# A change to a kernel

A Trainium2 kernel in raw Bass. Each change is traced through the code before it is run; then its result is given, and at the end why.

## The inputs

From the reference program:

~~~python
kernel_name = 'mk_xattn_ffn_d4_seqx_r4_22c72f'
~~~

The reference program's inputs, by name, type and shape:

~~~text
x: float32 [8, 256, 256]
ctx_768: float32 [8, 256, 192]
mask_BxS2_bf1: bool [8, 256]
L0_xattn_Wq: float32 [256, 256]
L0_xattn_Wk: float32 [192, 256]
L0_xattn_Wv: float32 [192, 256]
L0_xattn_Wo: float32 [256, 256]
L0_ffn_Wr: float32 [256, 8]
L0_ffn_W1: float32 [8, 256, 1024]
L0_ffn_W2: float32 [8, 1024, 256]
L1_xattn_Wv: float32 [128, 256]
L1_xattn_bv: float32 [128]
L1_xattn_Wt: float32 [128, 192]
L1_xattn_bt: float32 [128]
L1_ffn_wqkv: float32 [2, 256, 1536]
L1_ffn_q_scale: float32 [2, 64]
L1_ffn_k_scale: float32 [2, 64]
L1_ffn_wo: float32 [2, 512, 256]
L1_ffn_ln_g: float32 [2, 256]
L1_ffn_ln_b: float32 [2, 256]
L1_ffn_w1: float32 [2, 256, 1364]
L1_ffn_b1: float32 [2, 1364]
L1_ffn_w2: float32 [2, 682, 256]
L1_ffn_b2: float32 [2, 256]
L2_xattn_Wq: float32 [256, 256]
L2_xattn_bq: float32 [256]
L2_xattn_Wk: float32 [192, 256]
L2_xattn_bk: float32 [256]
L2_xattn_Wv: float32 [192, 256]
L2_xattn_bv: float32 [256]
L2_xattn_Wo: float32 [256, 256]
L2_xattn_bo: float32 [256]
L2_xattn_scale: float32 [1]
L2_ffn_Wg: float32 [256, 8]
L2_ffn_W1: float32 [8, 256, 1024]
L2_ffn_b1: float32 [8, 1024]
L2_ffn_W2: float32 [8, 1024, 256]
L2_ffn_b2: float32 [8, 256]
L2_ffn_Ws1: float32 [256, 1024]
L2_ffn_bs1: float32 [1024]
L2_ffn_Ws2: float32 [1024, 256]
L2_ffn_bs2: float32 [256]
L3_xattn_Wq: float32 [256, 256]
L3_xattn_Wk: float32 [192, 256]
L3_xattn_Wv: float32 [192, 256]
L3_xattn_Wo: float32 [256, 256]
L3_xattn_bo: float32 [256]
L3_ffn_router_weight: float32 [16, 256]
L3_ffn_router_bias: float32 [16]
L3_ffn_w_gate: float32 [16, 128, 256]
L3_ffn_w_up: float32 [16, 128, 256]
L3_ffn_w_down: float32 [16, 256, 128]
~~~

## The kernel

This version passes the check below. Parts that the changes do not touch are left out, as marked.

~~~python
from contextlib import ExitStack
import numpy as np
import concourse.bass as bass
from concourse import mybir
F32 = mybir.dt.float32
BF16 = mybir.dt.bfloat16
F32R = mybir.dt.float32r
U8, U32, I32 = mybir.dt.uint8, mybir.dt.uint32, mybir.dt.int32
ALU = mybir.AluOpType
ACT = mybir.ActivationFunctionType
AX_X = mybir.AxisListType.X
ds = bass.ds
P = 128
B, S, D = 8, 256, 256
# ... lines 15 to 24 left out
HEADS, HD, SLOT = 16, 16, 32
# ... lines 26 to 31 left out
DEPTH, LH, LD, WIN = 2, 8, 64, 128
# ... lines 33 to 38 left out
qk_put v_proj v_put scored max_put max_turned q_topped scored_T exped weighed summed o_normed o_turned o_put y_done
# ... lines 40 to 83 left out
        self.ps = ctx.enter_context(nc.psum_tensor("ps", [P, 8, 512], F32))
# ... lines 85 to 135 left out
        diff, scaled, both, square = self.diff[at], self.scaled[at], self.sum[at], self.square[at]
# ... lines 137 to 293 left out
                return nc.scalar.activation(dst, src, ACT.Identity, scale=affine[:, 0, k:k + 1], bias=affine[:, 1, k:k + 1])
            for t in range(NT):
                act.wait_ge(*turned(t + 1))
                put_half(c.xT[:, 0, t * P:(t + 1) * P], c.ps[:, t % RING, 0:P], 0)
                n = P - t % 2
                put_half(c.xT[:, 1, t * P + 1:t * P + 1 + n], c.ps[:, t % RING, P:P + n], 1).then_inc(put.sem, 1)
            act.wait_ge(*first_made(1))
            put_half(c.xT[:, 1].rearrange("p (b s) -> p b s", s=S)[:, :, 0], c.ps[:, F_BANK, 0:B], 1)
    stepped.spent(count[0])
    for sgn, n in ((halves, 1), (shifted, 1), (variance, len(NORM_GROUPS)), (powered, len(NORM_GROUPS)),
                   (raised, len(NORM_GROUPS)), (raised_put, len(NORM_GROUPS)), (normed, NT), (turned, NT), (put, NT),
                   (first_set, 1), (first_made, 1)):
        sgn.spent(n)
def xattn_phase(c, tag, masked=False, scale=0.25, biased=False, scale_in=False):
    nc, ctx, dram = c.nc, ExitStack(), c.dram
    names = ("weights_in", "mask_step", "k_proj", "k_put", "k_rest_put", "q_proj", "q_put", "q_rest_put", "dve_step",
             "variance", "powered", "normed", "turned", "xT_put", "v_proj", "v_put", "scored", "max_put",
             "max_turned", "q_topped", "scored_T", "exped", "weighed", "o_put", "o_turned", "inverted", "o_normed",
             "on_turned", "on_put", "y_done", "y_added", "bias_added")
    (loaded, mstep, k_proj, k_put, k_rest, q_proj, q_put, q_rest, stepped, variance, powered, normed, turned, x_put, v_proj, v_put, scored, max_put, max_turned, topped, scored_T, exped, weighed, o_put, o_turned, inverted, o_normed, on_turned, on_put, y_done, y_added, bias_added) = (
        c.sig(n) for n in names)
    k_sent, q_sent, rows_set = c.sig("keys_sent"), c.sig("queries_sent"), c.sig("rows_set")
    k_in = [c.sig("first_keys_in"), c.sig("second_keys_in"), c.sig("third_keys_in")]
    q_in = [c.sig("even_queries_in"), c.sig("odd_queries_in")]
# ... lines 318 to 324 stand in the diff
    ROWS_M = 3 * HD + masked
    MAX_AT = ROWS_M
    ROWS_S = ROWS_M + 1
    K_LOADS = 6 + 2 * masked
    with ctx:
        def sb(name, shape, dt=F32):
            return c.sb("xa_" + name, shape, dt, ctx)
        wq, wk, wv, wo = (sb(n, [P, KD, D]) for n in ("wq", "wk", "wv", "wo"))
        qcol = sb("qcol", [P, KD]) if scale_in else None
        qscale = sb("qscale", [P, 1]) if scale_in else None
        bo = sb("bo", [P, 1, D]) if biased else None
        khl, qhl = sb("khl", [P, 2, KD, S], F32R), sb("qhl", [P, 2, KD, S], F32R)
        ks, qs = sb("ks", [P, K_BUFS, PAIRS, S], F32R), sb("qs", [P, Q_BUFS, PAIRS, S], F32R)
        xs = sb("row", [P, 4, D])
        rstd, var = sb("rstd", [P, NT]), sb("var", [P, NT])
        moments = Moments(c, sb, [P, NT])
        mean = moments.mean
        consts = sb("consts", [1, 2, S])
        va = sb("v", [P, 2, 2, HEADS, SLOT])
        mx, mxT = sb("mx", [P, 2, 2, P]), sb("mxT", [P, 2, S], F32R)
        ot, on, onT = sb("ot", [P, 2, CH, S]), sb("on", [P, 2, D]), sb("onT", [P, KD, S])
        rec = sb("rec", [P, 2, HEADS])
        pT = c.xn[:].rearrange("p a d -> p (a d)").rearrange("p (h k q) -> p h k q", h=SLOTS, k=2)
        if masked:
# ... lines 349 to 375 left out
        def _(sp):
# ... lines 377 to 393 left out
            def stack_keys(b):
                sp.wait_ge(*k_sent(16 * b + 16))
                if b >= K_BUFS:
                    sp.wait_ge(*scored_T(HEADS * (b - K_BUFS + 1)))
                parts = dram["x_keys"][b].rearrange("(a g j r) t -> a j r g t", a=2, g=PAIRS, j=2)
                for j in range(2):
                    for n, part in enumerate((0, 0, 1)):
                        at = 64 * j + HD * n
                        sp.dma_start(ks[at:at + HD, b % K_BUFS].bitcast(F32), parts[part, j]
                                     ).then_inc(k_in[b % 3].sem, 16)
                    if masked:
                        at = 64 * j + 3 * HD
                        sp.dma_start(ks[at:at + 1, b % K_BUFS].bitcast(F32),
                                     mbias[:, b * S:(b + 1) * S].bitcast(F32).unsqueeze(1).to_broadcast([1, PAIRS, S])
                                     ).then_inc(k_in[b % 3].sem, 16)
            def stack_queries(b):
                sp.wait_ge(*q_sent(16 * b + 16))
                if b >= Q_BUFS:
                    sp.wait_ge(*scored_T(HEADS * (b - Q_BUFS + 1)))
                parts = dram["x_queries"][b].rearrange("(a g j r) t -> a j r g t", a=2, g=PAIRS, j=2)
                for j in range(2):
                    for n, part in enumerate((0, 1, 0)):
                        at = 64 * j + HD * n
                        sp.dma_start(qs[at:at + HD, b % Q_BUFS].bitcast(F32), parts[part, j]
                                     ).then_inc(q_in[b % 2].sem, 16)
            if masked:
                sp.wait_ge(*mstep(MSTEPS))
            send_keys(0)
            stack_keys(0)
            send_queries(0)
            stack_queries(0)
            send_keys(1)
            stack_keys(1)
            send_queries(1)
            stack_queries(1)
            send_keys(2)
            stack_keys(2)
            for b in range(B):
                if b + 2 < B:
                    send_queries(b + 2)
                    stack_queries(b + 2)
                if b + 3 < B:
                    send_keys(b + 3)
                    stack_keys(b + 3)
        @block.tensor
        def _(pe):
            def turn_rows(b):
                pe.wait_ge(*normed(b + 1))
                if b < 3:
                    pe.wait_ge(*k_rest(b + 1))
                else:
                    pe.wait_ge(*v_put(b - 1))
                for k in range(KD):
                    for t in range(2):
                        ins = nc.tensor.transpose(c.ps[:, W_BANK, k * S + t * P:k * S + (t + 1) * P],
                                                  xs[:, 2 * (b % 2) + t, k * P:(k + 1) * P], c.ident[:])
                ins.then_inc(turned.sem, 1)
            def project_keys(b):
                pe.wait_ge(*q_rest(b))
                if b == 2:
                    pe.wait_ge(*v_put(1))
                for ch in range(KD):
                    for k in range(KD):
                        ins = nc.tensor.matmul(c.ps[:, W_BANK, ch * S:(ch + 1) * S], wk[:, k, ch * P:(ch + 1) * P],
                                               c.ctxT[:, k, b * S:(b + 1) * S], start=(k == 0), stop=(k == KD - 1))
                ins.then_inc(k_proj.sem, 1)
            def project_queries(b):
                pe.wait_ge(*x_put(b + 1))
                for ch in range(KD):
                    for k in range(KD):
                        ins = nc.tensor.matmul(c.ps[:, W_BANK, ch * S:(ch + 1) * S], wq[:, k, ch * P:(ch + 1) * P],
                                               c.xT[:, k, b * S:(b + 1) * S], start=(k == 0), stop=(k == KD - 1))
                ins.then_inc(q_proj.sem, 1)
            def project_values(b):
                if b:
                    pe.wait_ge(*k_rest(min(b + 3, B)))
                pe.wait_ge(*q_rest(min(b + 2, B)))
                pe.wait_ge(*v_put(b))
                for kt in range(2):
                    at = b * S + kt * P
                    for k in range(KD):
                        ins = nc.tensor.matmul(c.ps[:, W_BANK, kt * D:(kt + 1) * D], c.ctxT[:, k, at:at + P],
                                               wv[:, k], start=(k == 0), stop=(k == KD - 1))
                ins.then_inc(v_proj.sem, 1)
            def score(b, h, qt):
                r, n = 64 * (h % 2), h // 2
                ins = nc.tensor.matmul(c.ps[:, M_BANK + h % 2, qt * S:(qt + 1) * S],
                                       qs[r:r + ROWS_M, b % Q_BUFS, n, qt * P:(qt + 1) * P],
                                       ks[r:r + ROWS_M, b % K_BUFS, n], start=True, stop=True)
                if qt:
                    ins.then_inc(scored.sem, 1)
            def score_T(b, n, h, kt):
                r = 64 * (h % 2)
                ins = nc.tensor.matmul(c.ps[:, S_BANK + (HEADS * b + n) % 3, kt * S:(kt + 1) * S],
                                       ks[r:r + ROWS_S, b % K_BUFS, h // 2, kt * P:(kt + 1) * P],
# ... lines 489 to 509 stand in the diff
                    pe.wait_ge(*y_added(b - 1))
                else:
                    pe.wait_ge(*o_normed(2 * b - 2))
                for qt in range(2):
                    ins = nc.tensor.transpose(c.ps[:, Y_BANK, qt * P:(qt + 1) * P], mx[:, half, qt], c.ident[:])
                ins.then_inc(max_turned.sem, 1)
            def weigh(b, ch):
                pe.wait_ge(*exped(HEADS * b + HPCH * (ch + 1)))
                pe.wait_ge(*o_put(CH * b + ch))
                if ch == 0:
                    pe.wait_ge(*v_put(b + 1))
                for kt in range(2):
                    for j in range(HPCH):
                        h = ch * HPCH + j
                        ins = nc.tensor.matmul(c.ps[j * SLOT:(j + 1) * SLOT, O_BANK, 0:S], va[:, b % 2, kt, h],
                                               pT[:, h % SLOTS, kt], start=(kt == 0), stop=(kt == 1),
                                               tile_position=(0, j * SLOT))
                ins.then_inc(weighed.sem, 1)
            def turn_out(b, qt):
                pe.wait_ge(*o_put(CH * b + CH))
                if qt:
                    pe.wait_ge(*o_normed(2 * b + 1))
                else:
                    pe.wait_ge(*(topped(2 * b + 4) if b + 1 < B else y_added(b)))
                for ch in range(CH):
                    ins = nc.tensor.transpose(c.ps[:, Y_BANK, ch * P:(ch + 1) * P],
                                              ot[:, b % 2, ch, qt * P:(qt + 1) * P], c.ident[:])
                ins.then_inc(o_turned.sem, 1)
            def turn_back(b):
                pe.wait_ge(*o_normed(2 * b + 2))
                pe.wait_ge(*topped(min(2 * b + 5, 2 * B)))
                for k in range(KD):
                    for qt in range(2):
                        ins = nc.tensor.transpose(c.ps[:, Y_BANK, k * S + qt * P:k * S + (qt + 1) * P],
                                                  on[:, qt, k * P:(k + 1) * P], c.ident[:])
                ins.then_inc(on_turned.sem, 1)
            def output(b):
                pe.wait_ge(*on_put(b + 1))
                for qt in range(2):
                    for k in range(KD):
                        ins = nc.tensor.matmul(c.ps[:, Y_BANK, qt * D:(qt + 1) * D], onT[:, k, qt * P:(qt + 1) * P],
                                               wo[:, k], start=(k == 0), stop=(k == KD - 1))
                ins.then_inc(y_done.sem, 1)
            pe.wait_ge(*loaded(16 * n_loads))
            pe.wait_ge(*mstep(MSTEPS))
            project_keys(0)
            turn_rows(0)
            project_queries(0)
            project_keys(1)
# ... lines 559 to 604 stand in the diff
            turn_back(B - 1)
            output(B - 1)
        @block.scalar
        def _(act):
            bank = c.ps[:, W_BANK].rearrange("p (c t) -> p c t", c=KD)
            def put_rows(b):
                act.wait_ge(*turned(b + 1))
                nc.scalar.copy(c.xT[:, :, b * S:(b + 1) * S], bank).then_inc(x_put.sem, 1)
            def lead_keys(b):
                act.wait_ge(*k_proj(b + 1))
                act.wait_ge(*k_sent(16 * b))
                if masked:
                    ins = nc.scalar.activation(khl[:, 0], bank, ACT.Identity, scale=anyk[:, b:b + 1])
                else:
                    ins = nc.scalar.copy(khl[:, 0], bank)
                ins.then_inc(k_put.sem, 1)
            def lead_queries(b):
                act.wait_ge(*q_proj(b + 1))
                act.wait_ge(*q_sent(16 * b))
                if scale_in:
                    for ch in range(KD):
                        ins = nc.scalar.activation(qhl[:, 0, ch], bank[:, ch], ACT.Identity, bias=qcol[:, ch:ch + 1])
                else:
                    ins = nc.scalar.copy(qhl[:, 0], bank)
                ins.then_inc(q_put.sem, 1)
            def put_values(b):
                act.wait_ge(*v_proj(b + 1))
                act.wait_ge(*weighed(CH * (b - 1)))
                nc.scalar.copy(va[:, b % 2, :, :, 0:HD],
                               c.ps[:, W_BANK].rearrange("p (k h d) -> p k h d", k=2, h=HEADS)).then_inc(v_put.sem, 1)
            def put_maxima(b, half):
                act.wait_ge(*max_turned(2 * b + half + 1))
                act.wait_ge(*max_in[half](32 * b))
                nc.scalar.copy(mxT[0:HALF, half], c.ps[0:HALF, Y_BANK, 0:S]).then_inc(topped.sem, 1)
            def send_maxima(b, half):
                act.wait_ge(*topped(2 * b + half + 1))
                act.dma_start(dram["x_maxima"][b, half], mxT[0:HALF, half].bitcast(F32)
                              ).then_inc(max_sent[half].sem, 16)
            def top_queries(b, half):
                act.wait_ge(*max_sent[half](16 * b + 16))
                for j in range(2):
                    at = 64 * j + MAX_AT
                    act.dma_start(qs[at:at + 1, b % Q_BUFS, 4 * half:4 * half + 4].bitcast(F32),
                                  dram["x_maxima"][b:b + 1, half, 4 * j:4 * j + 4]).then_inc(max_in[half].sem, 16)
            def weights(b, n):
                h = n ^ 1
                act.wait_ge(*scored_T(HEADS * b + n + 1))
                act.wait_ge(*weighed(CH * b + h // HPCH - 1))
                nc.scalar.activation(pT[:, h % SLOTS].rearrange("p k q -> p (k q)"),
                                     c.ps[:, S_BANK + (HEADS * b + n) % 3], ACT.Exp).then_inc(exped.sem, 1)
            def put_o(b, ch):
                act.wait_ge(*weighed(CH * b + ch + 1))
                if ch == 0:
                    act.wait_ge(*o_turned(2 * b - 2))
                nc.scalar.copy(ot[:, b % 2, ch], c.ps[:, O_BANK, 0:S]).then_inc(o_put.sem, 1)
            def put_back(b):
                act.wait_ge(*on_turned(b + 1))
                act.wait_ge(*y_done(b))
                nc.scalar.copy(onT[:].rearrange("p k q -> p (k q)"), c.ps[:, Y_BANK]).then_inc(on_put.sem, 1)
            act.wait_ge(*consts_set(1))
            for j in range(2):
                at = 64 * j + MAX_AT
                act.dma_start(ks[at:at + 1].bitcast(F32).rearrange("p n g s -> p (n g) s"),
                              consts[:, 0:1].to_broadcast([1, K_BUFS * PAIRS, S])).then_inc(rows_set.sem, 16)
                if masked:
                    act.dma_start(qs[at - 1:at].bitcast(F32).rearrange("p n g s -> p (n g) s"),
                                  consts[:, 1:2].to_broadcast([1, Q_BUFS * PAIRS, S])).then_inc(rows_set.sem, 16)
            act.wait_ge(*mstep(MSTEPS))
            lead_keys(0)
            put_rows(0)
            lead_queries(0)
            lead_keys(1)
            put_rows(1)
            lead_queries(1)
            put_values(0)
            put_maxima(0, 0)
# ... lines 681 to 718 stand in the diff
            for half in range(2):
                act.wait_ge(*max_in[half](32 * B))
        @block.vector
        def _(dve):
            bank = c.ps[:, W_BANK].rearrange("p (c t) -> p c t", c=KD)
            chain = Steps(stepped)
            def find_moments(n):
                lo, hi = GROUPS[n]
                if masked:
                    for t in range(lo, hi):
                        ins = tile_stats(c, t)
                    chain.link(dve, ins)
                st, at = c.stats[:, lo:hi], (slice(None), slice(lo, hi))
                chain.link(dve, moments.join(dve, chain, at, (st[:, :, 0, 1], st[:, :, 1, 1]),
                                             (st[:, :, 0, 2], st[:, :, 1, 2]), D // 4, mean[at], moments.total[at]))
                nc.vector.tensor_scalar(var[at], moments.total[at], 1.0 / D, EPS, ALU.mult, ALU.add
                                        ).then_inc(variance.sem, 1)
                count[0] = chain.n
            def normalise_rows(b):
                dve.wait_ge(*powered(1 if 2 * b < GROUPS[0][1] else 2))
                dve.wait_ge(*turned(b - 1))
                for t in range(2):
                    n = 2 * b + t
                    ins = nc.vector.tensor_scalar(xs[:, 2 * (b % 2) + t], c.x[:, n], mean[:, n:n + 1],
                                                  rstd[:, n:n + 1], ALU.subtract, ALU.mult)
# ... lines 744 to 762 left out
            def rest_keys(b):
                dve.wait_ge(*k_put(b + 1))
                if masked:
                    ins = nc.vector.scalar_tensor_tensor(khl[:, 1], bank, anyk[:, b:b + 1], khl[:, 0].bitcast(F32),
                                                         ALU.mult, ALU.subtract)
                else:
                    ins = nc.vector.tensor_tensor(khl[:, 1], bank, khl[:, 0].bitcast(F32), ALU.subtract)
                ins.then_inc(k_rest.sem, 1)
            def rest_queries(b):
                dve.wait_ge(*q_put(b + 1))
                if scale_in:
                    for ch in range(KD):
                        ins = nc.vector.scalar_tensor_tensor(qhl[:, 1, ch], bank[:, ch], qcol[:, ch:ch + 1],
                                                             qhl[:, 0, ch].bitcast(F32), ALU.add, ALU.subtract)
                else:
                    ins = nc.vector.tensor_tensor(qhl[:, 1], bank, qhl[:, 0].bitcast(F32), ALU.subtract)
                ins.then_inc(q_rest.sem, 1)
            def maximum(b, h):
                half, col = h // HALF, 4 * (h % 2) + h % HALF // 2
                dve.wait_ge(*scored(HEADS * b + h + 1))
                if h % HALF == 0:
                    dve.wait_ge(*max_turned(2 * (b - 1) + half + 1))
                nc.vector.tensor_reduce(mx[:, half, :, col],
                                        c.ps[:, M_BANK + h % 2].rearrange("p (t n) -> p t n", t=2), AX_X, ALU.max
                                        ).then_inc(max_put.sem, 1)
            def normalise_out(b, qt):
                dve.wait_ge(*o_turned(2 * b + qt + 1))
                if qt == 0:
                    dve.wait_ge(*on_turned(b))
                heads = c.ps[:, Y_BANK].rearrange("p (h s) -> p h s", h=HEADS)
                nc.vector.reciprocal(rec[:, qt], heads[:, :, HD]).then_inc(inverted.sem, 1)
                dve.wait_ge(*inverted(2 * b + qt + 1))
                nc.vector.tensor_tensor(on[:, qt].rearrange("p (h d) -> p h d", h=HEADS), heads[:, :, 0:HD],
                                        rec[:, qt].unsqueeze(2).to_broadcast([P, HEADS, HD]), ALU.mult
                                        ).then_inc(o_normed.sem, 1)
            def add(b):
                dve.wait_ge(*y_done(b + 1))
                if biased:
                    dve.wait_ge(*bias_added(b + 1))
                xb = c.x[:, 2 * b:2 * b + 2].rearrange("p t d -> p (t d)")
                nc.vector.tensor_tensor(xb, xb, c.ps[:, Y_BANK], ALU.add).then_inc(y_added.sem, 1)
            def measure(b):
                dve.wait_ge(*y_added(b + 1))
                for t in range(2):
                    tile_stats(c, 2 * b + t)
            normalise_rows(0)
            rest_keys(0)
            normalise_rows(1)
            rest_queries(0)
            rest_keys(1)
            find_moments(1)
            rest_queries(1)
            for h in range(HEADS):
                maximum(0, h)
                if h == 11:
                    normalise_rows(2)
# ... lines 819 to 840 stand in the diff
            add(B - 1)
            measure(B - 1)
    loaded.spent(16 * n_loads)
    rows_set.spent(16 * 2 * (1 + masked))
    consts_set.spent(1)
    stepped.spent(count[0])
    for sgn in (variance, powered):
        sgn.spent(len(GROUPS))
    mstep.spent(MSTEPS)
    if biased:
        bias_added.spent(B)
    for sgn in (k_sent, q_sent):
        sgn.spent(16 * B)
    for n in range(3):
        k_in[n].spent(16 * K_LOADS * len(range(n, B, 3)))
    for par in range(2):
        q_in[par].spent(16 * 6 * (B // 2))
        max_sent[par].spent(16 * B)
        max_in[par].spent(32 * B)
    for sgn, n in ((k_proj, 1), (k_put, 1), (k_rest, 1), (q_proj, 1), (q_put, 1), (q_rest, 1),
                   (normed, 1), (turned, 1), (x_put, 1), (v_proj, 1), (v_put, 1), (scored, HEADS),
                   (max_put, HEADS), (max_turned, 2), (topped, 2), (scored_T, HEADS), (exped, HEADS), (weighed, CH),
                   (o_put, CH), (o_turned, 2), (inverted, 2), (o_normed, 2), (on_turned, 1), (on_put, 1), (y_done, 1),
                   (y_added, 1)):
# ... lines 865 to 887 left out
def softmax_router(c, tag, top, weights, slots, rows_back, firsts, passed=None, shared=None):
    nc, ctx = c.nc, ExitStack()
    loaded, made, copied, step_s = c.sig("weights_in"), c.sig("logits"), c.sig("logitsT_put"), c.sig("dve_step")
    shifted, exped, chosen, counted = c.sig("shifted"), c.sig("exped"), c.sig("chosen"), c.sig("counted")
    with ctx:
# ... lines 893 to 899 left out
        before, run = sb("before", [P, 2, NT, E]), sb("run", [P, NT, E])
# ... lines 901 to 928 left out
        def _(act):
# ... lines 930 to 933 left out
            nc.scalar.activation(pr[:].rearrange("p t e -> p (t e)"), v[:].rearrange("p t e -> p (t e)"),
                                 ACT.Exp).then_inc(exped.sem, 1)
# ... lines 936 to 938 left out
        def _(dve):
# ... lines 940 to 947 left out
            dve.wait_ge(*exped(1))
# ... lines 949 to 991 left out
            for n in range(top):
# ... lines 993 to 995 left out
                step.link(dve, nc.vector.tensor_reduce(weights[:, n], gt[:, :, 1], AX_X, ALU.add))
# ... lines 997 to 1000 left out
            if top == 2:
                step.link(dve, nc.vector.tensor_tensor(s[:], weights[:, 0], weights[:, 1], ALU.add))
                step.link(dve, nc.vector.tensor_scalar(s[:], s[:], 1e-9, None, ALU.add))
                step.link(dve, nc.vector.reciprocal(s[:], s[:]))
                step.link(dve, nc.vector.tensor_tensor(weights[:], weights[:],
# ... lines 1006 to 1013 left out
    for sgn in (shifted, exped, chosen, counted):
# ... lines 1015 to 1145 left out
def expert_phases(c, tag):
# ... lines 1147 to 1154 left out
    with ctx:
        weights = c.sb("weights", [P, top, NT], ctx=ctx)
# ... lines 1157 to 1164 left out
        softmax_router(c, tag, top, weights, slots, rows_back, firsts, passed, shared)
# ... lines 1166 to 1180 left out
        def experts(eng, body, after=None, pairs=(0, E // 2)):
# ... lines 1182 to 1240 left out
        def _(dve):
# ... lines 1242 to 1252 left out
            for t in range(NT):
# ... lines 1254 to 1256 left out
                for n in range(top):
# ... lines 1258 to 1260 left out
                    nc.vector.scalar_tensor_tensor(xt, got, weights[:, n, t:t + 1], xt, ALU.mult, ALU.add
# ... lines 1262 to 1285 left out
def grouped_router(c, cw, x_lead, x_less, first):
    nc, ctx = c.nc, ExitStack()
    loaded, made, copied, step_s = c.sig("weights_in"), c.sig("logits"), c.sig("logitsT_put"), c.sig("dve_step")
    scored, lead_put, rest_put = c.sig("exped"), c.sig("x_lead_put"), c.sig("x_rest_put")
    n, per = E3, E3 // NGRP3
    with ctx:
# ... lines 1292 to 1295 left out
        score, choice, hot = sb("score", [P, NT, n]), sb("choice", [P, NT, n]), sb("hot", [P, NT, n])
# ... lines 1297 to 1314 left out
        def _(act):
# ... lines 1316 to 1319 left out
            nc.scalar.activation(score[:].rearrange("p t e -> p (t e)"), c.ps[:, 2, 0:NT * n], ACT.Sigmoid
# ... lines 1321 to 1335 left out
        def _(dve):
# ... lines 1337 to 1339 left out
            step.link(dve, nc.vector.tensor_tensor(choice[:], score[:], bias[:].to_broadcast([P, NT, n]), ALU.add))
# ... lines 1341 to 1366 left out
            step.link(dve, nc.vector.tensor_tensor(hot[:], hot[:], score[:], ALU.mult))
# ... lines 1368 to 1381 left out
def grouped_experts(c):
# ... lines 1383 to 1389 left out
    with ctx:
# ... lines 1391 to 1432 left out
        def following(step, e, par, g, more):
            if g + 1 < NG:
                step(e, par, g + 1)
            elif more:
# ... lines 1437 to 1597 left out
def local_projections(c, d, z, qT, kT, v, t1, t2, wqkv, w_in, fetch):
# ... lines 1599 to 1604 left out
    HALF = LD // 2
    with ctx:
# ... lines 1607 to 1620 left out
        def rotate(engine, eng, step, tt, side):
            a = t1[:, tt, side].rearrange("p (h d) -> p h d", h=LH)
            b = t2[:, tt, side].rearrange("p (h d) -> p h d", h=LH)
            for lo, hi in ((0, HALF), (HALF, LD)):
                src = a[:, :, HALF - lo:HALF - lo + HALF]
                step.mark(engine.tensor_tensor(
                    b[:, :, lo:hi], src, tab[:, side, 1, tt, lo:hi].unsqueeze(1).to_broadcast([P, LH, HALF]), ALU.mult))
# ... lines 1628 to 1651 left out
        def _(pe):
            def turn_rows(i, bank_read):
                pe.wait_ge(*z_staged(i + 1))
                pe.wait_ge(*bank_read)
                for k in range(KD):
                    for tt in range(2):
                        ins = nc.tensor.transpose(c.ps[:, 6, k * S + tt * P:k * S + (tt + 1) * P],
                                                  zst[:, tt, k * P:(k + 1) * P], c.ident[:])
                ins.then_inc(h_turned.sem, 1)
# ... lines 1661 to 1682 left out
            turn_rows(0, h_put(0))
# ... lines 1684 to 1686 left out
            turn_rows(1, h_put(1))
            with pe.Fori(1, B - 1) as i:
# ... lines 1689 to 1691 left out
                turn_rows(i + 1, qk_put(4 * i - 2))
# ... lines 1693 to 1700 left out
        def _(act):
            def put_rows(i):
                act.wait_ge(*h_turned(i + 1))
                act.wait_ge(*qkv_done(2 * i))
                nc.scalar.copy(hs[:, 0, :], c.ps[:, 6, 0:S])
                nc.scalar.copy(hs[:, 1, 1:S], c.ps[:, 6, S:2 * S - 1]).then_inc(h_put.sem, 1)
            def take(i, tt, between=None):
# ... lines 1708 to 1711 left out
                if between is not None:
                    put_rows(between)
# ... lines 1714 to 1721 left out
            put_rows(0)
# ... lines 1723 to 1736 left out
        def _(dve):
            dve.wait_ge(*loaded(32))
            step = Steps(pair_s)
            for side in range(2):
# ... lines 1741 to 1743 left out
                for lo, hi in ((0, HALF), (HALF, LD)):
                    step.mark(nc.vector.tensor_tensor(
                        tab[:, side, 1, :, lo:hi], rope[:, side, 1, :, lo:hi],
                        g[:, HALF - lo:HALF - lo + HALF].unsqueeze(1).to_broadcast([P, 2, HALF]), ALU.mult))
# ... lines 1748 to 1774 left out
def local_weighing(c, d, z, zstats, qT, kT, v, wo, mask, w, w_in):
    nc, ctx, dram = c.nc, ExitStack(), c.dram
    names = ("output_weights_in", "dve_pair", "q_staged", "v_staged", "scored", "max_put", "max_negated", "exped", "inverted",
             "p_normed", "p_turned", "p_put", "weighed", "o_put", "y_done", "y_added")
    (loaded, pair_s, q_staged, v_staged, scored, topped, negated, exped, inverted, p_normed, p_turned, p_put,
# ... lines 1780 to 1782 left out
    with ctx:
# ... lines 1784 to 1793 left out
        def ahead(step, by, i, h, more):
            if h + by < LH:
                step(i, h + by)
            elif more:
# ... lines 1798 to 1813 left out
        def _(pe):
            pe.wait_ge(*pair_s(2))
            def score(i, h):
                r, hc = LD * (h % 2), h // 2
                pe.wait_ge(*q_staged(HC * i + hc + 1))
                pe.wait_ge(*exped(LH * i + h + 1 - AHEAD))
                bank = c.ps[:, 1 + h % AHEAD, :]
                nc.tensor.matmul(bank[:, 0:3 * WIN], identb[:], maskb[:], start=True, stop=False)
                nc.tensor.matmul(bank[:, 0:WIN], qst[r:r + LD, hc, 0:WIN], kst[r:r + LD, hc, 0:WIN],
                                 start=False, stop=False)
                nc.tensor.matmul(bank[:, WIN:3 * WIN], qst[r:r + LD, hc, WIN:S], kst[r:r + LD, hc, :],
                                 start=False, stop=True).then_inc(scored.sem, 1)
# ... lines 1826 to 1832 left out
            def weigh(i, hc):
                pe.wait_ge(*p_put(LH * i + 2 * hc + 2))
                if hc == 0:
                    pe.wait_ge(*v_staged(i + 1))
                    pe.wait_ge(*o_put(2 * i))
                    pe.wait_ge(*added(2 * i))
                for kt, lo in ((0, 0), (1, WIN)):
                    for j in range(2):
                        h = 2 * hc + j
                        out = c.ps[j * LD:(j + 1) * LD, 5 + hc // 2, hc % 2 * S + lo:(hc % 2 + 1) * S]
                        ins = nc.tensor.matmul(out, vst[:, kt, h * LD:(h + 1) * LD],
                                               pT[:, j, 2 * kt * WIN:(2 + kt) * WIN], start=(kt == 0), stop=(kt == 1),
                                               tile_position=(0, j * LD))
                ins.then_inc(weighed.sem, 1)
# ... lines 1847 to 1853 left out
            def head(i, h, more=True, pair=None):
                ahead(score, AHEAD, i, h, more)
                if pair:
                    weigh(*pair)
                turn(i, h)
            def sequence(i, more):
# ... lines 1860 to 1864 left out
                else:
                    weigh(i, LH // 2 - 1)
                output(i)
            for h in range(AHEAD):
                score(0, h)
# ... lines 1870 to 1875 left out
        def _(act):
            def weights(i, h):
                act.wait_ge(*negated(LH * i + h + 1))
                act.wait_ge(*p_turned(LH * i + h + 1 - AHEAD))
                for n, (lo, hi) in enumerate(SPLIT):
                    ins = nc.scalar.activation(pr[:, h % AHEAD, lo:hi], c.ps[:, 1 + h % AHEAD, lo:hi], ACT.Exp,
                                               bias=nm[:, h, n:n + 1], accum_out=rs[:, h, n:n + 1])
                ins.then_inc(exped.sem, 1)
# ... lines 1884 to 1887 left out
            def put_o(i, n):
                act.wait_ge(*weighed(LH // 2 * i + 2 * n + 2))
                act.wait_ge(*y_done(i))
                nc.scalar.copy(ot[:, 2 * n:2 * n + 2].rearrange("p c s -> p (c s)"), c.ps[:, 5 + n, :]
                               ).then_inc(o_put.sem, 1)
            def head(i, h, more=True):
                put(i, h)
                ahead(weights, AHEAD - 2, i, h, more)
            def sequence(i, more):
                for h in range(2, LH):
                    head(i, h, more)
                    if h == LH // 2 + 1:
                        put_o(i, 0)
                put_o(i, 1)
# ... lines 1902 to 1904 left out
            for h in range(AHEAD - 2):
                weights(0, h)
# ... lines 1907 to 1912 left out
        def _(dve):
# ... lines 1914 to 1918 left out
            def maximum(i, h):
                dve.wait_ge(*scored(LH * i + h + 1))
                for n, (lo, hi) in enumerate(SPLIT):
                    ins = nc.vector.tensor_reduce(mx[:, h, n:n + 1], c.ps[:, 1 + h % AHEAD, lo:hi], AX_X, ALU.max)
                ins.then_inc(topped.sem, 1)
                dve.wait_ge(*topped(LH * i + h + 1))
                nc.vector.tensor_scalar(nm[:, h], mx[:, h], -1.0, None, ALU.mult).then_inc(negated.sem, 1)
            def norm(i, h):
                n = LH * i + h + 1
                dve.wait_ge(*exped(n))
# ... lines 1929 to 1934 left out
            def head(i, h, more=True):
                norm(i, h)
                ahead(maximum, AHEAD - 1, i, h, more)
# ... lines 1938 to 1953 left out
            for h in range(AHEAD - 1):
                maximum(0, h)
# ... lines 1956 to 1962 left out
    for sgn, n in ((q_staged, HC), (v_staged, 1), (scored, LH), (topped, LH), (negated, LH), (exped, LH),
# ... lines 1964 to 2240 left out
def kernel(**inputs):
# ... lines 2242 to 2255 left out
    dram["x_maxima"] = nc.dram_tensor("x_maxima", (B, 2, HEADS // 2, S), _mybir.dt.float32, kind="Internal").ap()
# ... lines 2257 to 2259 left out
~~~

## The check

Each version is built for the chip and then run in the instruction-level simulator with its race detector on. The run must end, and the outputs must be finite and agree with the reference within bounds. A version can fail by a data race, a semaphore race, a deadlock, NaN or inf, wrong values, a read of memory that it has not written, or a refusal by the build. The simulator fills memory that was never written with NaN and refuses most reads of bytes that still belong to an earlier tile.

## Change 1, to the kernel above

~~~diff
--- before.py
+++ after.py
@@ -318,7 +318,7 @@
     max_sent = [c.sig("lower_max_sent"), c.sig("upper_max_sent")]
     max_in = [c.sig("lower_max_in"), c.sig("upper_max_in")]
     PAIRS, HALF, CH, HPCH, SLOTS = HEADS // 2, HEADS // 2, 4, 4, 8
-    K_BUFS, Q_BUFS = 4, 3
+    K_BUFS, Q_BUFS, STEPS = 4, 3, HEADS // 2
     GROUPS = ((0, 4), (4, NT))
     consts_set = c.sig("consts_set")
     count = [0]
@@ -489,21 +489,22 @@
                                        qs[r:r + ROWS_S, b % Q_BUFS, h // 2], start=True, stop=True)
                 if kt:
                     ins.then_inc(scored_T.sem, 1)
-            def step(b, n):
-                if b + 1 < B:
-                    if n == 0:
-                        pe.wait_ge(*k_in[(b + 1) % 3](16 * K_LOADS * ((b + 1) // 3 + 1)))
-                        pe.wait_ge(*q_in[(b + 1) % 2](16 * 6 * ((b + 1) // 2 + 1)))
-                    pe.wait_ge(*max_put(HEADS * (b + 1) + n - 1))
-                if b >= 0:
-                    if n % HALF == 0:
-                        pe.wait_ge(*max_in[n // HALF](32 * b + 32))
-                    pe.wait_ge(*exped(HEADS * b + n - 2))
-                for t in range(2):
+            def step(b, k):
+                for n in (2 * k, 2 * k + 1):
                     if b + 1 < B:
-                        score(b + 1, n, t)
+                        if n == 0:
+                            pe.wait_ge(*k_in[(b + 1) % 3](16 * K_LOADS * ((b + 1) // 3 + 1)))
+                            pe.wait_ge(*q_in[(b + 1) % 2](16 * 6 * ((b + 1) // 2 + 1)))
+                        pe.wait_ge(*max_put(HEADS * (b + 1) + n - 1))
                     if b >= 0:
-                        score_T(b, n, n ^ 1, t)
+                        if n % HALF == 0:
+                            pe.wait_ge(*max_in[n // HALF](32 * b + 32))
+                        pe.wait_ge(*exped(HEADS * b + n - 2))
+                    for t in range(2):
+                        if b + 1 < B:
+                            score(b + 1, n, t)
+                        if b >= 0:
+                            score_T(b, n, n ^ 1, t)
             def turn_maxima(b, half):
                 pe.wait_ge(*max_put(HEADS * b + HALF * (half + 1)))
                 if half:
@@ -559,46 +560,49 @@
             turn_rows(1)
             project_queries(1)
             pe.wait_ge(*rows_set(16 * 2 * (1 + masked)))
-            for n in range(HEADS):
-                step(-1, n)
-                if n == 4:
+            for k in range(STEPS):
+                step(-1, k)
+                if k == 2:
                     project_values(0)
-                elif n == HALF:
+                elif k == 4:
                     turn_maxima(0, 0)
-                elif n == 11:
+                elif k == 5:
                     project_keys(2)
+                elif k == 7:
+                    turn_rows(2)
             for b in range(B):
-                for n in range(HEADS):
-                    step(b, n)
-                    if n == 0 and b + 2 < B:
-                        turn_rows(b + 2)
-                    elif n == 1:
+                for k in range(STEPS):
+                    step(b, k)
+                    if k == 0:
                         turn_maxima(b, 1)
-                    elif n == 2 and b:
-                        weigh(b - 1, CH - 1)
-                    elif n == 4:
-                        if b + 2 < B:
-                            project_queries(b + 2)
+                        if b:
+                            weigh(b - 1, CH - 1)
+                    elif k == 1 and b + 2 < B:
+                        project_queries(b + 2)
+                    elif k == 2:
                         if b:
                             turn_out(b - 1, 0)
-                    elif n == 5:
                         weigh(b, 0)
-                    elif n == 6 and b:
-                        turn_out(b - 1, 1)
-                    elif n == 7 and b + 3 < B:
-                        project_keys(b + 3)
-                    elif n == 9:
+                    elif k == 3:
+                        if b + 3 < B:
+                            project_keys(b + 3)
+                        if b:
+                            turn_out(b - 1, 1)
+                    elif k == 4:
+                        weigh(b, 1)
                         if b + 1 < B:
                             turn_maxima(b + 1, 0)
-                        weigh(b, 1)
-                    elif n == 10 and b:
-                        turn_back(b - 1)
-                    elif n == 11 and b + 1 < B:
-                        project_values(b + 1)
-                    elif n == 12 and b:
+                    elif k == 5:
+                        if b + 1 < B:
+                            project_values(b + 1)
+                        if b:
+                            turn_back(b - 1)
+                    elif k == 6 and b:
                         output(b - 1)
-                    elif n == 13:
+                    elif k == 7:
                         weigh(b, 2)
+                        if b + 3 < B:
+                            turn_rows(b + 3)
             weigh(B - 1, CH - 1)
             turn_out(B - 1, 0)
             turn_out(B - 1, 1)
@@ -681,38 +685,37 @@
             send_maxima(0, 0)
             top_queries(0, 0)
             lead_keys(2)
+            put_rows(2)
             for b in range(B):
-                for n in range(HEADS):
-                    weights(b, n)
-                    if n == 1:
+                for k in range(STEPS):
+                    if k == 6 and b:
+                        put_back(b - 1)
+                    weights(b, 2 * k)
+                    weights(b, 2 * k + 1)
+                    if k == 0:
                         put_maxima(b, 1)
-                    elif n == 2:
                         send_maxima(b, 1)
-                        if b + 2 < B:
-                            put_rows(b + 2)
-                    elif n == 3 and b:
-                        put_o(b - 1, CH - 1)
-                    elif n == 4:
+                        if b:
+                            put_o(b - 1, CH - 1)
+                    elif k == 1 and b + 2 < B:
+                        lead_queries(b + 2)
+                    elif k == 2:
                         top_queries(b, 1)
-                        if b + 2 < B:
-                            lead_queries(b + 2)
-                    elif n == 6:
                         put_o(b, 0)
-                    elif n == 8 and b + 3 < B:
+                    elif k == 3 and b + 3 < B:
                         lead_keys(b + 3)
-                    elif n == 9 and b + 1 < B:
-                        put_maxima(b + 1, 0)
-                    elif n == 10:
+                    elif k == 4:
                         if b + 1 < B:
+                            put_maxima(b + 1, 0)
                             send_maxima(b + 1, 0)
                         put_o(b, 1)
-                    elif n == 11:
-                        if b:
-                            put_back(b - 1)
-                    elif n == 12 and b + 1 < B:
+                    elif k == 5 and b + 1 < B:
+                        put_values(b + 1)
+                    elif k == 6 and b + 1 < B:
                         top_queries(b + 1, 0)
-                        put_values(b + 1)
-                    elif n == 14:
+                    elif k == 7:
+                        if b + 3 < B:
+                            put_rows(b + 3)
                         put_o(b, 2)
             put_o(B - 1, CH - 1)
             put_back(B - 1)
@@ -819,22 +822,24 @@
                 elif h == 13:
                     rest_keys(2)
             for b in range(B):
-                for n in range(HEADS):
+                for k in range(STEPS):
                     if b + 1 < B:
-                        maximum(b + 1, n)
-                    if n == 5 and b:
+                        maximum(b + 1, 2 * k)
+                        maximum(b + 1, 2 * k + 1)
+                    if k == 1 and b + 2 < B:
+                        rest_queries(b + 2)
+                    elif k == 2 and b:
                         normalise_out(b - 1, 0)
-                    elif n == 6 and b + 2 < B:
-                        rest_queries(b + 2)
-                    elif n == 7 and b:
-                        normalise_out(b - 1, 1)
-                    elif n == 9 and b + 3 < B:
-                        rest_keys(b + 3)
-                    elif n == 11 and b + 3 < B:
+                    elif k == 3:
+                        if b + 3 < B:
+                            rest_keys(b + 3)
+                        if b:
+                            normalise_out(b - 1, 1)
+                    elif k == 5 and b + 3 < B:
                         normalise_rows(b + 3)
-                    elif n == 13 and b:
+                    elif k == 6 and b:
                         add(b - 1)
-                    elif n == 15 and b:
+                    elif k == 7 and b:
                         measure(b - 1)
             normalise_out(B - 1, 0)
             normalise_out(B - 1, 1)
~~~

### Trace

1. Hunks in order.
- Hunk 1 adds `STEPS = HEADS // 2` = 8, a Python number.
- Hunk 2: `step(b, k)` issues heads 2k and 2k+1 back to back. It touches M_BANK (2 banks), S_BANK (3 banks), k_in, q_in, max_put, max_in and exped.
- Hunk 3: PE jobs move to pair boundaries. `turn_rows(2)` moves into the prologue, and later `turn_rows(b+3)` sits at k=7 instead of `turn_rows(b+2)` at n=0. W_BANK, Y_BANK and O_BANK are touched.
- Hunk 4: ACT jobs are regrouped. `put_rows(2)` goes ahead of the loop, and `put_back` comes before the weights of k=6.
- Hunk 5: DVE jobs are regrouped. `rest_queries` moves to k=1, ahead of `normalise_out(b-1,0)`.

2. Do the per-head waits still protect the banks? `max_put(HEADS*(b+1)+n-1)` for n=5 needs maximum(b+1,3), the last reader of M_BANK+1. `exped(HEADS*b+n-2)` for n=5 needs weights(b,2), the last reader of S bank (16b+5)%3. Both waits remain inside the `for n` loop. DVE runs maxima 2k and 2k+1 before its jobs. PE at step k needs at most maximum 2k-1 and weights 2k-2, both from group k-1. No circular need arises inside a pair.

3. W_BANK, prologue. project_values(0) runs at k=2, project_keys(2) at k=5 with `q_rest(2)` and `v_put(1)`, and turn_rows(2) at k=7. `turn_rows(2)` takes the `b < 3` branch and waits `k_rest(3)` and `normed(3)`. DVE gives these at h=13 and h=11. Before h=13 it needs scored(14), issued at k=6. rest_keys(2) needs `k_put(3)` from lead_keys(2), which follows top_queries(0,0) on ACT; that needs only turn_maxima(0,0) at k=4. Then put_rows(2) waits `turned(3)`. In step(-1,7), n=15 waits max_put(14), met by maximum(0,13), ahead of rest_keys. No cycle.

4. W_BANK, body at b=3. project_queries(5), k=1, waits `x_put(6)`, from put_rows(5) at ACT k=7 of b=2. project_keys(6), k=3, waits `q_rest(6)`, from DVE k=1. project_values(4), k=5, waits k_rest(7), q_rest(6) and v_put(4). turn_rows(6), k=7, waits `v_put(b-1)` with b=6, so v_put(5), which is put_values(4) at ACT k=5. Each writer waits for the last reader. At b=0, turn_rows(3) waits v_put(2), from put_values(1). At b=6, project_values(7) waits k_rest(8), q_rest(8) and v_put(7). Closed at both ends.

5. Is xs overwritten early, now that turn_rows has moved relative to DVE? normalise_rows(b+3), k=5, waits `turned(b+2)`, so rows b+1 have left slot (b+1)%2, the slot being written. That turn was issued at k=7 of iteration b-2. PE reaches turn_rows(b+3) at k=7 after normed(b+4). put_rows writes xT columns belonging only to its batch.

6. Y_BANK, PE order in a body trip: turn_maxima(b,1), turn_out(b-1,0), turn_out(b-1,1), turn_maxima(b+1,0), turn_back(b-1), output(b-1). At b=3:
- turn_maxima(3,1) waits y_added(2), which is add(1) after output(1) at b=2.
- turn_out(2,0) waits topped(8), which is put_maxima(3,1).
- turn_out(2,1) waits o_normed(5), which is normalise_out(2,0).
- turn_maxima(4,0) waits o_normed(6).
- turn_back(2) waits topped(9) and o_normed(6).
- output(2) waits on_put(3), which is put_back(2).
Every reader is named by the next writer's wait.

7. Early Y_BANK trips lack those jobs. turn_maxima(0,1) waits y_added(-1), which orders nothing. Step(0,0) before it waits `max_in[0](32)`, whose DMAs follow max_sent and topped(1). turn_maxima(1,0) at k=4 waits o_normed(0). Does anything cover the read of turn_maxima(0,1)? n=8 in the same k=4 step waits `max_in[1](32)`, behind topped(2). turn_maxima(1,1) is covered by max_in[0](64). At b=7, turn_back(6) waits topped(16), already given. After the loop, turn_out(7,0) waits y_added(7), from add(6).

8. Moving put_back ahead of the k=6 weights could hang. put_back(b-1) needs on_turned(b), PE k=5, after step n=11 and project_values(b+1). Those need maximum(b+1,9), weights(b,8), k_rest(b+4) and q_rest(b+3), all from ACT k=4 or earlier and DVE k=4 or earlier. Nothing needs weights(b,12). ACT put_values(b+1), k=5, needs v_proj(b+2), issued ahead of turn_back. No cycle.

9. weigh and put_o. weigh(b,0), k=2, needs exped(16b+4), o_put(4b) and v_put(b+1): ACT k=1, k=0 and k=5 of the previous trip. put_o(b-1,3), ACT k=0, needs weighed(4b), PE k=0, and that PE job needs o_put(4b-1) from put_o(b-1,2), ACT k=7 earlier. Placing turn_out before weigh at PE k=2 is harmless, since turn_out needs only ACT k=0 results. weigh(b,1), k=4, needs exped(16b+8) and put_o(b,0) from ACT k=2. weigh(b,2), k=7, needs exped(16b+12) and put_o(b,1).
For pT slots, weights n=4 waits weighed(4b), n=8 waits 4b+1 (PE k=2), n=12 waits 4b+2 (PE k=4), and the next n=0 waits 4b+3 (PE k=7). All are issued earlier. The n^1 order stays inside a pair, so chunk counts cover whole chunks.

10. k=7 has ACT putting rows before put_o(b,2), with PE issuing weigh(b,2) and then turn_rows(b+3). put_rows waits turned(b+4); turn_rows waits only v_put(b+2) and normed(b+4), and does not need put_o(b,2). Closed.
At k=3, lead_keys(b+3) waits k_proj(b+4), PE k=3 after q_rest(b+3). That comes from rest_queries at DVE k=1, which waits q_put(b+3), ACT k=1. DVE then does rest_keys, then normalise_out(b-1,1), in the order of PE's project_keys and turn_out(b-1,1).

11. SP and its rotating semaphores. stack_queries(b+2) waits q_sent, whose data need PE project_queries(b+2) at k=1 of b. PE waited q_in for batch b at step(b-1,0), so the parity semaphore has no overlap. stack_keys(b+3) shares k_in with batch b, likewise awaited. Its `scored_T(16b)` for K_BUFS=4 is met before k=3 of b. SP still alternates queries(b+2) then keys(b+3), which matches PE.
For max_in[0], top_queries(b+1,0) at ACT k=6 follows turn_maxima(b+1,0), which PE issues after its own wait at step(b,0). For max_in[1], the next increments need turn_maxima(b+1,1), after step(b,4)'s wait. The top_queries(b+1,0) target is qs slot (b+1)%3, row MAX_AT, outside the ROWS_M rows that score reads.

12. mx and on. maximum(b+1,8) at DVE k=4 waits max_turned(2b+2), PE k=0. maximum(b+1,0) waits max_turned(2b+1), PE k=4 of the previous trip. normalise_out(b-1,0) waits on_turned(b-1), already issued. add(b-1), k=6, waits output(b-1) from PE k=6, and measure follows y_added(b). Lines on bias_added and powered are left out; their printed waits keep their counts.

13. Operands, shapes and allocations are unchanged, so no build refusal is indicated. All job counts per phase stay the same: turn_rows covers 0,1, then 2, then 3..7, and put_rows likewise, so the spent totals hold. The riskiest new access is the early turn_rows(b+3) into W_BANK, closed by `pe.wait_ge(*v_put(b - 1))`, and for batch 2 by `k_rest(b + 1)`. The riskiest wait is the advanced put_back, closed in step 8. The forecast is a pass.

Verdict before the run: it passes the check (chance of passing: 90 in 100).

### Result

The version passed the check. It also gave the right result on a Trainium2 chip.

## Why change 1 passed

A near version failed with a data race:

~~~text
PsumBankConflict: PSUM bank conflict (core 0): PE WRITE(ps) and the earlier Activation READ(ps) both use PSUM bank 7, partitions 0-31, and nothing orders them: the earlier instruction is Activation instruction #16 and engine PE is only synchronized with Activation instructions through #11.
Prior Instruction I-1953 : ACT Activation wait:S[keys_sent]>=32 out=[dt.float32r@xa_khl_14_set:[[1024, 128], [1, 512]]] in=[dt.float32@ps_set+3584:[[4096, 128], [1, 512]], 0, dt.float32@xa_anyk_37_set+2:[[8, 128], [1, 1]], 0] func=ActivationFunctionType.Identity  update:S[k_put]++1
[cut]
~~~

From that version to this one:

~~~diff
--- before.py
+++ after.py
@@ -440,5 +440,5 @@
             def turn_rows(b):
                 pe.wait_ge(*normed(b + 1))
-                if b < 2:
+                if b < 3:
                     pe.wait_ge(*k_rest(b + 1))
                 else:
~~~

The tightest place is the moved `turn_rows(2)`, now at k=7 of the prologue, after `project_keys(2)` filled W_BANK at k=5. ACT's `lead_keys(2)` and DVE's `rest_keys(2)` read that bank before PE may overwrite it. With `if b < 3:`, `turn_rows(2)` waits `k_rest(3)`. That increment comes from `rest_keys(2)`, which itself waits `k_put(3)`, so both reads are covered.

The near version had `if b < 2:`, so batch 2 waited `v_put(1)`, given by `put_values(0)`, ahead of `lead_keys(2)` on ACT. The prior instruction in the message waits `keys_sent` >= 32, reads `anyk` at +2 and updates `k_put`: it is `lead_keys(2)`. The PE write is not named; likely it is `turn_rows(2)`.

No other wait fills the gap. `step(-1, 7)` waits at most `max_put(14)`, from `maximum(0, 13)`, and DVE issues `rest_keys(2)` just after that. In the kernel before the change, `turn_rows(2)` followed `step(0, 0)`, whose `max_put(15)` already lies behind `rest_keys(2)`.

The rule is in the message, and the Trainium skill's PSUM page says the same: two engines on one bank and quadrant need an order between them. Later batches are kept by `v_put(b - 1)`.

The trace in hindsight. The forecast was right. Step 13 decides it by naming `v_put(b - 1)` and, for batch 2, `k_rest(b + 1)`. Step 3 supplies the numbers: `k_rest(3)` given after h=13, while n=15 waits only `max_put(14)`. Step 3 uses them to exclude a deadlock and does not say that the k_rest wait alone orders ACT's bank read; the near version's run shows it. The pass settles for the simulator the advanced `put_back` of step 8 and the Y_BANK order of steps 6 and 7; the chip's right result is a separate report. Step 12 rests partly on left-out lines for `bias_added` and `powered`, and step 7 on how a wait for a negative count is treated, which is not printed.

To carry over. When a job that overwrites a shared PSUM bank is moved earlier in a pipelined schedule, recheck each special first-trip branch of its guard: that wait, or one that the engine has already passed at the new place, must cover the last reader, since an incidental wait on the old path may no longer come first.
